# A change to a kernel

A Trainium2 kernel in raw Bass. Each change is traced through the code before it is run; then its result is given, and at the end why.

## The inputs

From the reference program:

~~~python
kernel_name = 'mk_conv_preact_d1_conv_nchw192_ee3bb5'
~~~

The reference program's inputs, by name, type and shape:

~~~text
x: float32 [8, 192, 128, 128]
L0_conv_Wi: float32 [64, 192]
L0_conv_bi: float32 [64]
L0_conv_W_ih: float32 [192, 64]
L0_conv_W_hh: float32 [192, 64]
L0_conv_b_ih: float32 [192]
L0_conv_b_hh: float32 [192]
L0_conv_Wo: float32 [192, 64]
L0_conv_bo: float32 [192]
~~~

## The kernel

This version passes the check below.

~~~python
import concourse.bass as bass
from concourse import mybir
from contextlib import ExitStack
def gru_scan_2d_kernel(nc: bass.Bass, x, wi_t, bi, w_ih_t, w_hh_t, b_ih, b_hh, wo_t, bo,
                       avg_part, sel_low, sel_high_a, sel_high_b, out):
    fp32 = mybir.dt.float32
    ALU = mybir.AluOpType
    ACT = mybir.ActivationFunctionType
    B, C, HH, WW = x.shape
    D = wi_t.shape[1]
    P = 128
    GROUPS = 32
    EPS = 1e-5
    PX = HH * WW
    PAIRS = B // 2
    T = WW
    N = HH
    N2 = 2 * N
    TILE = 512
    TILES = PX // TILE
    XSLOTS = 4
    OSLOTS = 2
    CLOW = P
    CHIGH = C - CLOW
    SPART = C * PX // P
    CHUNK = 768
    CPI = SPART // CHUNK
    BNF = CHUNK // 2
    NSTAT = 2 * CPI
    UN = 4
    N_WEIGHT_LOADS = 6 + 2 * (5 + 3 * 4)
    assert CPI * UN == T and CHIGH == D == 64 and HH == WW == P
    x_px = x.rearrange("b c h w -> b c (h w)")
    out_px = out.rearrange("b c h w -> b c (h w)")
    x_flat = x.rearrange("b c h w -> b (c h w)").rearrange("b (p m) -> b p m", p=P)
    ctx = ExitStack()
    with ctx:
        def sb(name, shape, dt=fp32):
            return ctx.enter_context(nc.sbuf_tensor(name, shape, dt))
        def sem(name):
            return ctx.enter_context(nc.semaphore(name))
        seq = sb("seq", [P, PX])
        hsum = sb("hsum", [P, PX])
        xt = sb("xt", [P, XSLOTS, 3, TILE])
        ot = sb("ot", [P, OSLOTS, 3, TILE])
        sx = sb("sx", [P, 2, CHUNK])
        bn = sb("bn", [P, 2, NSTAT * 6])
        h = sb("h", [P, 2, 2, N2])
        r = sb("r", [P, 2, N2])
        z = sb("z", [P, 2, N2])
        t1 = sb("t1", [P, 2, N2])
        t2 = sb("t2", [P, 2, N2])
        n = sb("n", [P, 2, N2])
        d = sb("d", [P, 2, N2])
        e = sb("e", [P, 2, N2])
        wi_low = sb("wi_low", [P, D])
        wi_high = sb("wi_high", [P, P])
        wa = sb("wa", [P, D])
        wb = sb("wb", [P, D])
        wc = sb("wc", [P, P])
        wx = sb("wx", [P, 3, P])
        wh = sb("wh", [P, 3, P])
        wo_a = sb("wo_a", [P, P])
        wo_b = sb("wo_b", [P, P])
        wo_c = sb("wo_c", [P, P])
        s_avg = sb("s_avg", [P, P])
        s_low = sb("s_low", [P, P])
        s_ha = sb("s_ha", [P, P])
        s_hb = sb("s_hb", [P, P])
        bih = sb("bih", [P, 3])
        bhh = sb("bhh", [P, 3])
        brz = sb("brz", [P, 2])
        bi2 = sb("bi2", [P, 1])
        bo_low = sb("bo_low", [P, 1])
        bo_high = sb("bo_high", [P, 1])
        mv = sb("mv", [P, 2, 2])
        sm = sb("sm", [P, 12, 3])
        bseq = sb("bseq", [P, 1])
        spare = sb("spare", [P, 16])
        bank = [ctx.enter_context(nc.psum_tensor(f"bank{i}", [P, TILE], fp32)) for i in range(8)]
        rx_ps = [bank[0], bank[3]]
        hn_ps = [bank[1], bank[4]]
        z_ps = [bank[2], bank[5]]
        fin_ps = [bank[0:3], bank[3:6]]
        proj_ps = bank[6:8]
        stat_ps = bank[6]
        w_loaded = sem("w_loaded")
        w_zeroed = sem("w_zeroed")
        w_ready = sem("w_ready")
        x_loaded = [sem(f"x_loaded{i}") for i in range(XSLOTS)]
        x_finished = sem("x_finished")
        out_stored = [sem(f"out_stored{i}") for i in range(OSLOTS)]
        sx_loaded = [sem(f"sx_loaded{i}") for i in range(2)]
        sx_used = [sem(f"sx_used{i}") for i in range(2)]
        stat_dve = sem("stat_dve")
        stat_pe = sem("stat_pe")
        stat_sd = sem("stat_sd")
        seq_ready = sem("seq_ready")
        proj_ready = sem("proj_ready")
        fin_ready = sem("fin_ready")
        pre_r = [sem(f"pre_r{c}") for c in range(2)]
        pre_n = [sem(f"pre_n{c}") for c in range(2)]
        pre_z = [sem(f"pre_z{c}") for c in range(2)]
        r_ready = [sem(f"r_ready{c}") for c in range(2)]
        z_ready = [sem(f"z_ready{c}") for c in range(2)]
        t1_ready = [sem(f"t1_ready{c}") for c in range(2)]
        t2_ready = [sem(f"t2_ready{c}") for c in range(2)]
        n_ready = [sem(f"n_ready{c}") for c in range(2)]
        d_ready = [sem(f"d_ready{c}") for c in range(2)]
        e_ready = [sem(f"e_ready{c}") for c in range(2)]
        h_ready = [sem(f"h_ready{c}") for c in range(2)]
        h_added = [sem(f"h_added{c}") for c in range(2)]
        hsum_zeroed = sem("hsum_zeroed")
        H1 = T + 1
        NSD = 17
        NSP = 3
        seq_hw = seq[:, :].rearrange("p (h w) -> p h w", w=WW)
        hsum_hw = hsum[:, :].rearrange("p (h w) -> p h w", w=WW)
        def pixels(view, c, back, t):
            s = (T - 1) - t if back else t
            if c == 0:
                return view[:, :, bass.ds(s, 1)].rearrange("p h w -> p (h w)")
            return view[:, bass.ds(s, 1), :].rearrange("p h w -> p (h w)")
        block = ctx.enter_context(nc.Block())
        @block.sync
        def _(sp):
            loads = [(wi_low[:, :], wi_t[0:CLOW, :]), (s_avg[:, :], avg_part), (s_low[:, :], sel_low),
                     (s_ha[:, :], sel_high_a), (s_hb[:, :], sel_high_b)]
            bo_col = bo.rearrange("(c o) -> c o", o=1)
            bi_col = bi.rearrange("(c o) -> c o", o=1)
            loads.append((bo_low[:, :], bo_col[0:CLOW, :]))
            sp.wait_ge(w_zeroed, 1)
            for k in range(2):
                half = slice(k * D, (k + 1) * D)
                loads += [(wi_high[half, half], wi_t[CLOW:C, :]),
                          (wo_c[half, half], wo_t[:, CLOW:C]),
                          ((wo_a, wo_b)[k][half, :], wo_t[:, 0:CLOW]),
                          (bi2[half, :], bi_col),
                          (bo_high[half, :], bo_col[CLOW:C, :])]
                for g in range(3):
                    loads += [(wx[half, g, half], w_ih_t[:, g * D:(g + 1) * D]),
                              (wh[half, g, half], w_hh_t[:, g * D:(g + 1) * D]),
                              (bih[half, g:g + 1], b_ih.rearrange("(c o) -> c o", o=1)[g * D:(g + 1) * D, :]),
                              (bhh[half, g:g + 1], b_hh.rearrange("(c o) -> c o", o=1)[g * D:(g + 1) * D, :])]
            assert len(loads) == N_WEIGHT_LOADS
            for dst, src in loads:
                sp.dma_start(dst, src).then_inc(w_loaded, 16)
            def load_stats(pair):
                with sp.Fori(0, CPI) as i:
                    for a in range(2):
                        sp.wait_ge(sx_used[a], 1 + CPI * pair + i)
                        src = x_flat[bass.ds(2 * pair + a, 1), :, bass.ds(i * CHUNK, CHUNK)]
                        sp.dma_start(sx[:, a, :], src.rearrange("b p m -> (b p) m")).then_inc(sx_loaded[a], 16)
            def load_x(pair, i, s):
                img = 2 * pair
                px = bass.ds((i + s) * TILE, TILE)
                def src(k, lo, hi):
                    return x_px[bass.ds(img + k, 1), lo:hi, px].rearrange("b c n -> (b c) n")
                sp.dma_start(xt[:, s, 0, :], src(0, 0, CLOW)).then_inc(x_loaded[s], 16)
                sp.dma_start(xt[:, s, 1, :], src(1, 0, CLOW)).then_inc(x_loaded[s], 16)
                sp.dma_start(xt[0:D, s, 2, :], src(0, CLOW, C)).then_inc(x_loaded[s], 16)
                sp.dma_start(xt[D:P, s, 2, :], src(1, CLOW, C)).then_inc(x_loaded[s], 16)
            def pair_loads(g, stats):
                for s in range(XSLOTS):
                    sp.wait_ge(x_finished, TILES * g + s + 1)
                    load_x(g, 0, s)
                with sp.Fori(1, TILES // XSLOTS) as j:
                    i = j * XSLOTS
                    for s in range(XSLOTS):
                        sp.wait_ge(proj_ready, TILES * g + i + s - XSLOTS + 1)
                        load_x(g, i, s)
                if stats:
                    load_stats(g + 1)
                for s in range(XSLOTS):
                    sp.wait_ge(proj_ready, TILES * g + TILES - XSLOTS + s + 1)
                    load_x(g, 0, s)
                with sp.Fori(1, TILES // XSLOTS) as j:
                    i = j * XSLOTS
                    for s in range(XSLOTS):
                        sp.wait_ge(x_finished, TILES * g + i + s + 1)
                        load_x(g, i, s)
            load_stats(0)
            with sp.Fori(0, PAIRS - 1) as g:
                pair_loads(g, True)
            pair_loads(PAIRS - 1, False)
        @block.gpsimd
        def _(pool):
            for w in (wi_high, wo_a, wo_b, wo_c, wx):
                pool.memset(w[:], 0.0)
            pool.memset(wh[:], 0.0).then_inc(w_zeroed, 1)
            with pool.Fori(0, PAIRS) as g:
                with pool.Fori(0, T // 2) as j:
                    t0 = j * 2
                    pool.wait_ge(hsum_zeroed, g + 1)
                    for u in range(2):
                        for c in range(2):
                            pool.wait_ge(h_ready[c], H1 * g + t0 + u + 2)
                            pool.wait_ge(h_added[1 - c], 1 + T * g + t0 + u + c)
                            for back in range(2):
                                px = pixels(hsum_hw, c, back, t0 + u)
                                ins = pool.tensor_tensor(px, px, h[:, c, (u + 1) % 2, back * N:(back + 1) * N],
                                                         ALU.add)
                            ins.then_inc(h_added[c], 1)
        @block.scalar
        def _(act):
            with act.Fori(0, PAIRS) as g:
                act.wait_ge(stat_dve, NSD * g + 6)
                act.activation(sm[:, 1, :], sm[:, 0, :], ACT.Sqrt).then_inc(stat_sd, 1)
                act.wait_ge(stat_dve, NSD * g + NSD)
                with act.Fori(0, TILES // 2) as j:
                    i = j * 2
                    for s in range(2):
                        act.wait_ge(proj_ready, TILES * g + i + s + 1)
                        act.activation(seq[:, bass.ds((i + s) * TILE, TILE)], proj_ps[s][:, :], ACT.Identity,
                                       bias=bseq[:, 0:1]).then_inc(seq_ready, 1)
                with act.Fori(0, T) as t:
                    for c in range(2):
                        act.wait_ge(pre_r[c], T * g + t + 1)
                        act.activation(r[:, c, :], rx_ps[c][:, 0:N2], ACT.Sigmoid, bias=brz[:, 0:1])\
                           .then_inc(r_ready[c], 1)
                        act.wait_ge(pre_z[c], T * g + t + 1)
                        act.activation(z[:, c, :], z_ps[c][:, 0:N2], ACT.Sigmoid, bias=brz[:, 1:2])\
                           .then_inc(z_ready[c], 1)
                        act.wait_ge(t2_ready[c], 1 + T * g + t + 1)
                        act.activation(n[:, c, :], t2[:, c, :], ACT.Tanh, bias=bih[:, 2:3])\
                           .then_inc(n_ready[c], 1)
                def store(i, s):
                    act.wait_ge(x_finished, XSLOTS + TILES * g + i + s + 1)
                    px = bass.ds((i + s) * TILE, TILE)
                    def dst(k, lo, hi):
                        return out_px[bass.ds(2 * g + k, 1), lo:hi, px].rearrange("b c n -> (b c) n")
                    act.dma_start(dst(0, 0, CLOW), ot[:, s, 0, :]).then_inc(out_stored[s], 16)
                    act.dma_start(dst(1, 0, CLOW), ot[:, s, 1, :]).then_inc(out_stored[s], 16)
                    act.dma_start(dst(0, CLOW, C), ot[0:D, s, 2, :]).then_inc(out_stored[s], 16)
                    act.dma_start(dst(1, CLOW, C), ot[D:P, s, 2, :]).then_inc(out_stored[s], 16)
                with act.Fori(0, TILES // OSLOTS) as j:
                    i = j * OSLOTS
                    for s in range(OSLOTS):
                        store(i, s)
            for s in range(OSLOTS):
                act.wait_ge(out_stored[s], 64 * (PAIRS * TILES // OSLOTS + 1))
        @block.tensor
        def _(pe):
            pe.wait_ge(w_loaded, 16 * N_WEIGHT_LOADS)
            pe.wait_ge(w_ready, 4)
            with pe.Fori(0, PAIRS) as g:
                pe.wait_ge(stat_dve, NSD * g + 2)
                pe.matmul(stat_ps[:, 0:2], s_avg[:, :], mv[:, :, 0], start=True, stop=True).then_inc(stat_pe, 1)
                pe.wait_ge(stat_dve, NSD * g + 5)
                pe.matmul(stat_ps[:, 8:10], s_low[:, :], mv[:, 0, :], start=True, stop=True)
                pe.matmul(stat_ps[:, 10:12], s_low[:, :], mv[:, 1, :], start=True, stop=True)
                pe.matmul(stat_ps[:, 12:14], s_ha[:, :], mv[:, 0, :], start=True, stop=False)
                pe.matmul(stat_ps[:, 12:14], s_hb[:, :], mv[:, 1, :], start=False, stop=True).then_inc(stat_pe, 1)
                pe.wait_ge(stat_dve, NSD * g + 13)
                pe.matmul(stat_ps[:, 16:17], wi_high[:, :], sm[:, 8, 2:3], start=True, stop=False,
                          skip_group_check=True)
                pe.matmul(stat_ps[0:D, 16:17], wi_low[:, :], sm[:, 8, 0:1], start=False, stop=True,
                          skip_group_check=True)
                pe.matmul(stat_ps[D:P, 16:17], wi_low[:, :], sm[:, 8, 1:2], start=False, stop=True,
                          skip_group_check=True).then_inc(stat_pe, 1)
                with pe.Fori(0, TILES // XSLOTS) as j:
                    i = j * XSLOTS
                    pe.wait_ge(stat_dve, NSD * g + NSD)
                    pe.wait_ge(x_finished, XSLOTS + TILES * g)
                    for s in range(XSLOTS):
                        pe.wait_ge(x_loaded[s], 64 * (2 * (TILES // XSLOTS) * g + 1) + 16 * i)
                        pe.wait_ge(seq_ready, TILES * g + i + s + 1)
                        ps = proj_ps[s % 2]
                        pe.matmul(ps[:, :], wc[:, :], xt[:, s, 2, :], start=True, stop=False, skip_group_check=True)
                        pe.matmul(ps[0:D, :], wa[:, :], xt[:, s, 0, :], start=False, stop=True,
                                  skip_group_check=True)
                        pe.matmul(ps[D:P, :], wb[:, :], xt[:, s, 1, :], start=False, stop=True,
                                  skip_group_check=True).then_inc(proj_ready, 1)
                with pe.Fori(0, T // 2) as j:
                    t0 = j * 2
                    pe.wait_ge(seq_ready, 2 + TILES * (g + 1))
                    for u in range(2):
                        t = t0 + u
                        for c in range(2):
                            rx, hn, zz = rx_ps[c], hn_ps[c], z_ps[c]
                            def x_part(ps, col, gate, start):
                                for back in range(2):
                                    pe.matmul(ps[:, col + back * N:col + (back + 1) * N], wx[:, gate, :],
                                              pixels(seq_hw, c, back, t), start=start and back == 0, stop=False,
                                              skip_group_check=True)
                            pe.wait_ge(z_ready[c], 1 + T * g + t)
                            x_part(zz, 0, 1, True)
                            pe.wait_ge(t2_ready[c], 1 + T * g + t)
                            x_part(rx, 0, 0, True)
                            x_part(rx, N2, 2, False)
                            pe.wait_ge(h_ready[c], H1 * g + t + 1)
                            hc = h[:, c, u, :]
                            pe.matmul(rx[:, 0:N2], wh[:, 0, :], hc, start=False, stop=True,
                                      skip_group_check=True).then_inc(pre_r[c], 1)
                            pe.matmul(hn[:, 0:N2], wh[:, 2, :], hc, start=True, stop=True,
                                      skip_group_check=True).then_inc(pre_n[c], 1)
                            pe.matmul(zz[:, 0:N2], wh[:, 1, :], hc, start=False, stop=True,
                                      skip_group_check=True).then_inc(pre_z[c], 1)
                with pe.Fori(0, TILES // 2) as j:
                    i = j * 2
                    for c in range(2):
                        pe.wait_ge(h_added[c], 1 + T * (g + 1))
                    for s in range(2):
                        pe.wait_ge(x_finished, XSLOTS - 1 + TILES * g + i + s)
                        hs = hsum[:, bass.ds((i + s) * TILE, TILE)]
                        pe.matmul(fin_ps[s][0][:, :], wo_a[:, :], hs, start=True, stop=True)
                        pe.matmul(fin_ps[s][1][:, :], wo_b[:, :], hs, start=True, stop=True)
                        pe.matmul(fin_ps[s][2][:, :], wo_c[:, :], hs, start=True, stop=True).then_inc(fin_ready, 1)
        @block.vector
        def _(dve):
            tokens = [(x_finished, XSLOTS), (seq_ready, 2), (fin_ready, 1)] + [(o, 64) for o in out_stored]
            for c in range(2):
                tokens += [(s, 1) for s in (h_added[c], z_ready[c], t2_ready[c], sx_used[c])]
            for k, (token, count) in enumerate(tokens):
                dve.memset(spare[:, k:k + 1], 0.0).then_inc(token, count)
            dve.wait_ge(w_loaded, 16 * N_WEIGHT_LOADS)
            dve.tensor_tensor(brz[:, :], bih[:, 0:2], bhh[:, 0:2], ALU.add).then_inc(w_ready, 1)
            dve.tensor_scalar(wo_a[:, :], wo_a[:, :], 0.25, None, ALU.mult).then_inc(w_ready, 1)
            dve.tensor_scalar(wo_b[:, :], wo_b[:, :], 0.25, None, ALU.mult).then_inc(w_ready, 1)
            dve.tensor_scalar(wo_c[:, :], wo_c[:, :], 0.25, None, ALU.mult).then_inc(w_ready, 1)
            def chunk_stats(pair, i, a):
                dve.wait_ge(sx_loaded[a], 16 * (CPI * pair + i + 1))
                for k in range(2):
                    ins = dve.bn_stats(bn[:, a, :].rearrange("p (s k) -> p s k", k=12)[:, bass.ds(i, 1), 6 * k:6 * k + 6]
                                       .rearrange("p s k -> p (s k)"), sx[:, a, k * BNF:(k + 1) * BNF])
                ins.then_inc(sx_used[a], 1)
            def scan(g, stats):
                with dve.Fori(0, T // UN) as i:
                    for u in range(UN):
                        t = UN * i + u
                        for c in range(2):
                            old, new = h[:, c, u % 2, :], h[:, c, (u + 1) % 2, :]
                            k = T * g + t + 1
                            dve.wait_ge(pre_n[c], k)
                            dve.wait_ge(r_ready[c], k)
                            dve.scalar_tensor_tensor(out=t1[:, c, :], in0=hn_ps[c][:, 0:N2],
                                                     scalar=bhh[:, 2:3], in1=r[:, c, :], op0=ALU.add,
                                                     op1=ALU.mult).then_inc(t1_ready[c], 1)
                            dve.wait_ge(t1_ready[c], k)
                            dve.tensor_tensor(t2[:, c, :], rx_ps[c][:, N2:2 * N2], t1[:, c, :], ALU.add)\
                               .then_inc(t2_ready[c], 1)
                            if stats and u == 1:
                                chunk_stats(g + 1, i, c)
                            dve.wait_ge(n_ready[c], k)
                            dve.tensor_tensor(d[:, c, :], old, n[:, c, :], ALU.subtract).then_inc(d_ready[c], 1)
                            dve.wait_ge(z_ready[c], k + 1)
                            dve.wait_ge(d_ready[c], k)
                            dve.tensor_tensor(e[:, c, :], z[:, c, :], d[:, c, :], ALU.mult).then_inc(e_ready[c], 1)
                            dve.wait_ge(e_ready[c], k)
                            dve.wait_ge(h_added[c], T * g + t)
                            dve.tensor_tensor(new, n[:, c, :], e[:, c, :], ALU.add).then_inc(h_ready[c], 1)
            def stat_chain(g):
                base = NSD * g
                def done(k):
                    dve.wait_ge(stat_dve, base + k)
                for c in range(2):
                    dve.wait_ge(h_added[c], 1 + T * g)
                    dve.wait_ge(sx_used[c], 1 + CPI * (g + 1))
                    dve.memset(h[:, c, 0, :], 0.0).then_inc(h_ready[c], 1)
                for a in range(2):
                    dve.bn_aggr(mv[:, a, :], bn[:, a, :]).then_inc(stat_dve, 1)
                done(2)
                dve.wait_ge(stat_pe, NSP * g + 1)
                dve.tensor_tensor(sm[:, 2, 0:2], mv[:, :, 0], stat_ps[:, 0:2], ALU.subtract).then_inc(stat_dve, 1)
                done(3)
                dve.tensor_tensor(sm[:, 3, 0:2], sm[:, 2, 0:2], sm[:, 2, 0:2], ALU.mult).then_inc(stat_dve, 1)
                done(4)
                dve.tensor_tensor(mv[:, :, 1], mv[:, :, 1], sm[:, 3, 0:2], ALU.add).then_inc(stat_dve, 1)
                dve.wait_ge(stat_pe, NSP * g + 2)
                chan = stat_ps[:, 8:14].rearrange("p (i k) -> p i k", k=2)
                dve.tensor_scalar(sm[:, 0, :], chan[:, :, 1], EPS, None, ALU.add).then_inc(stat_dve, 1)
                dve.tensor_copy(sm[:, 4, :], chan[:, :, 0]).then_inc(stat_dve, 1)
                dve.wait_ge(stat_sd, g + 1)
                dve.reciprocal(sm[:, 5, :], sm[:, 1, :]).then_inc(stat_dve, 1)
                done(8)
                dve.tensor_tensor(sm[:, 6, :], sm[:, 5, :], sm[:, 5, :], ALU.mult).then_inc(stat_dve, 1)
                done(9)
                dve.tensor_tensor(sm[:, 7, :], sm[:, 6, :], sm[:, 0, :], ALU.mult).then_inc(stat_dve, 1)
                done(10)
                dve.tensor_scalar(sm[:, 10, :], sm[:, 7, :], -0.5, 1.5, ALU.mult, ALU.add).then_inc(stat_dve, 1)
                done(11)
                dve.tensor_tensor(sm[:, 11, :], sm[:, 5, :], sm[:, 10, :], ALU.mult).then_inc(stat_dve, 1)
                done(12)
                dve.scalar_tensor_tensor(out=sm[:, 8, :], in0=sm[:, 4, :], scalar=-1.0, in1=sm[:, 11, :],
                                         op0=ALU.mult, op1=ALU.mult).then_inc(stat_dve, 1)
                dve.tensor_scalar(wa[:, :], wi_low[:, :], sm[:, 11, 0:1], None, ALU.mult).then_inc(stat_dve, 1)
                dve.tensor_scalar(wb[:, :], wi_low[:, :], sm[:, 11, 1:2], None, ALU.mult).then_inc(stat_dve, 1)
                dve.tensor_scalar(wc[:, :], wi_high[:, :], sm[:, 11, 2:3], None, ALU.mult).then_inc(stat_dve, 1)
                dve.wait_ge(stat_pe, NSP * g + 3)
                dve.tensor_tensor(bseq[:, :], stat_ps[:, 16:17], bi2[:, :], ALU.add).then_inc(stat_dve, 1)
                dve.wait_ge(fin_ready, 1 + TILES * g)
                dve.memset(hsum[:, :], 0.0).then_inc(hsum_zeroed, 1)
            def finish(g):
                with dve.Fori(0, TILES // XSLOTS) as j:
                    i = j * XSLOTS
                    for s in range(XSLOTS):
                        o = s % OSLOTS
                        dve.wait_ge(x_loaded[s], 64 * ((2 * g + 1) * (TILES // XSLOTS) + 1) + 16 * i)
                        if s < OSLOTS:
                            dve.wait_ge(out_stored[o], 64 * ((TILES // OSLOTS) * g + 1) + 32 * i)
                        else:
                            dve.wait_ge(out_stored[o], 64 * ((TILES // OSLOTS) * g + 2) + 32 * i)
                        dve.wait_ge(fin_ready, 1 + TILES * g + i + s + 1)
                        for k in range(3):
                            ins = dve.scalar_tensor_tensor(
                                out=ot[:, o, k, :], in0=fin_ps[s % 2][k][:, :],
                                scalar=(bo_low if k < 2 else bo_high)[:, 0:1], in1=xt[:, s, k, :],
                                op0=ALU.add, op1=ALU.add)
                        ins.then_inc(x_finished, 1)
            with dve.Fori(0, CPI) as i:
                for a in range(2):
                    chunk_stats(0, i, a)
            with dve.Fori(0, PAIRS - 1) as g:
                stat_chain(g)
                scan(g, True)
                finish(g)
            stat_chain(PAIRS - 1)
            scan(PAIRS - 1, False)
            finish(PAIRS - 1)
def kernel(x, L0_conv_Wi, L0_conv_bi, L0_conv_W_ih, L0_conv_W_hh, L0_conv_b_ih, L0_conv_b_hh, L0_conv_Wo, L0_conv_bo):
    import numpy as np
    import concourse.bacc as bacc
    from concourse.bass_utils import run_bass_kernel_spmd
    part = np.arange(128) // 4
    chan = np.arange(192) // 6
    share = np.float32(0.25)
    avg_part = (part[:, None] == part[None, :]).astype(np.float32) * share
    sel = (part[:, None] == chan[None, :]).astype(np.float32) * share
    sel_high_a = np.zeros((128, 128), np.float32)
    sel_high_b = np.zeros((128, 128), np.float32)
    sel_high_a[:, 0:64] = sel[:, 128:192]
    sel_high_b[:, 64:128] = sel[:, 128:192]
    arrays = {
        "x": np.ascontiguousarray(x),
        "wi_t": np.ascontiguousarray(np.asarray(L0_conv_Wi).T),
        "bi": np.ascontiguousarray(L0_conv_bi),
        "w_ih_t": np.ascontiguousarray(np.asarray(L0_conv_W_ih).T),
        "w_hh_t": np.ascontiguousarray(np.asarray(L0_conv_W_hh).T),
        "b_ih": np.ascontiguousarray(L0_conv_b_ih),
        "b_hh": np.ascontiguousarray(L0_conv_b_hh),
        "wo_t": np.ascontiguousarray(np.asarray(L0_conv_Wo).T),
        "bo": np.ascontiguousarray(L0_conv_bo),
        "avg_part": avg_part,
        "sel_low": np.ascontiguousarray(sel[:, 0:128]),
        "sel_high_a": sel_high_a,
        "sel_high_b": sel_high_b,
    }
    nc = bacc.Bacc("TRN2", target_bir_lowering=False, num_devices=1)
    args = [nc.dram_tensor(name, a.shape, mybir.dt.from_np(a.dtype), kind="ExternalInput").ap()
            for name, a in arrays.items()]
    out = nc.dram_tensor("out", arrays["x"].shape, mybir.dt.float32, kind="ExternalOutput").ap()
    gru_scan_2d_kernel(nc, *args, out)
    return run_bass_kernel_spmd(nc, [arrays], core_ids=[0]).results[0]["out"]
~~~

## The check

Each version is built for the chip and then run in the instruction-level simulator with its race detector on. The run must end, and the outputs must be finite and agree with the reference within bounds. A version can fail by a data race, a semaphore race, a deadlock, NaN or inf, wrong values, a read of memory that it has not written, or a refusal by the build. The simulator fills memory that was never written with NaN and refuses most reads of bytes that still belong to an earlier tile.

## Change 1, to the kernel above

~~~diff
--- before.py
+++ after.py
@@ -4,6 +4,7 @@
 def gru_scan_2d_kernel(nc: bass.Bass, x, wi_t, bi, w_ih_t, w_hh_t, b_ih, b_hh, wo_t, bo,
                        avg_part, sel_low, sel_high_a, sel_high_b, out):
     fp32 = mybir.dt.float32
+    fp16 = mybir.dt.float16
     ALU = mybir.AluOpType
     ACT = mybir.ActivationFunctionType
     B, C, HH, WW = x.shape
@@ -28,6 +29,7 @@
     BNF = CHUNK // 2
     NSTAT = 2 * CPI
     UN = 4
+    PRO = SPART // (3 * TILE)
     N_WEIGHT_LOADS = 6 + 2 * (5 + 3 * 4)
     assert CPI * UN == T and CHIGH == D == 64 and HH == WW == P
     x_px = x.rearrange("b c h w -> b c (h w)")
@@ -39,7 +41,8 @@
             return ctx.enter_context(nc.sbuf_tensor(name, shape, dt))
         def sem(name):
             return ctx.enter_context(nc.semaphore(name))
-        seq = sb("seq", [P, PX])
+        seq_hi = sb("seq_hi", [P, PX], fp16)
+        seq_lo = sb("seq_lo", [P, PX], fp16)
         hsum = sb("hsum", [P, PX])
         xt = sb("xt", [P, XSLOTS, 3, TILE])
         ot = sb("ot", [P, OSLOTS, 3, TILE])
@@ -51,15 +54,20 @@
         t1 = sb("t1", [P, 2, N2])
         t2 = sb("t2", [P, 2, N2])
         n = sb("n", [P, 2, N2])
-        d = sb("d", [P, 2, N2])
-        e = sb("e", [P, 2, N2])
+        w = sb("w", [P, 2, N2])
+        v = sb("v", [P, 2, N2])
+        u_n = t1
+        h_hi = sb("h_hi", [P, 2, N2], fp16)
+        h_lo = sb("h_lo", [P, 2, N2], fp16)
         wi_low = sb("wi_low", [P, D])
         wi_high = sb("wi_high", [P, P])
         wa = sb("wa", [P, D])
         wb = sb("wb", [P, D])
         wc = sb("wc", [P, P])
-        wx = sb("wx", [P, 3, P])
-        wh = sb("wh", [P, 3, P])
+        w_parts = sb("w_parts", [P, 4, 3, P], fp16)
+        wx_hi, wx_lo, wh_hi, wh_lo = (w_parts[:, k] for k in range(4))
+        w_gru = hsum[:, 0:2 * 3 * P].rearrange("p (k g m) -> p k g m", k=2, g=3)
+        wx, wh = w_gru[:, 0], w_gru[:, 1]
         wo_a = sb("wo_a", [P, P])
         wo_b = sb("wo_b", [P, P])
         wo_c = sb("wo_c", [P, P])
@@ -69,14 +77,14 @@
         s_hb = sb("s_hb", [P, P])
         bih = sb("bih", [P, 3])
         bhh = sb("bhh", [P, 3])
-        brz = sb("brz", [P, 2])
+        brz = sb("brz", [P, 3])
         bi2 = sb("bi2", [P, 1])
         bo_low = sb("bo_low", [P, 1])
         bo_high = sb("bo_high", [P, 1])
         mv = sb("mv", [P, 2, 2])
         sm = sb("sm", [P, 12, 3])
         bseq = sb("bseq", [P, 1])
-        spare = sb("spare", [P, 16])
+        spare = sb("spare", [P, 32])
         bank = [ctx.enter_context(nc.psum_tensor(f"bank{i}", [P, TILE], fp32)) for i in range(8)]
         rx_ps = [bank[0], bank[3]]
         hn_ps = [bank[1], bank[4]]
@@ -106,15 +114,23 @@
         t1_ready = [sem(f"t1_ready{c}") for c in range(2)]
         t2_ready = [sem(f"t2_ready{c}") for c in range(2)]
         n_ready = [sem(f"n_ready{c}") for c in range(2)]
-        d_ready = [sem(f"d_ready{c}") for c in range(2)]
-        e_ready = [sem(f"e_ready{c}") for c in range(2)]
+        w_gate_ready = [sem(f"w_gate_ready{c}") for c in range(2)]
+        v_ready = [sem(f"v_ready{c}") for c in range(2)]
+        u_ready = [sem(f"u_ready{c}") for c in range(2)]
         h_ready = [sem(f"h_ready{c}") for c in range(2)]
+        hi_ready = [sem(f"hi_ready{c}") for c in range(2)]
+        lo_ready = [sem(f"lo_ready{c}") for c in range(2)]
+        SPLITS = [T + 1, T]
+        hi_seq_ready = sem("hi_seq_ready")
+        pro_loaded = [sem(f"pro_loaded{i}") for i in range(XSLOTS)]
+        pro_used = [sem(f"pro_used{i}") for i in range(XSLOTS)]
         h_added = [sem(f"h_added{c}") for c in range(2)]
         hsum_zeroed = sem("hsum_zeroed")
         H1 = T + 1
         NSD = 17
         NSP = 3
-        seq_hw = seq[:, :].rearrange("p (h w) -> p h w", w=WW)
+        seq_hi_hw = seq_hi[:, :].rearrange("p (h w) -> p h w", w=WW)
+        seq_lo_hw = seq_lo[:, :].rearrange("p (h w) -> p h w", w=WW)
         hsum_hw = hsum[:, :].rearrange("p (h w) -> p h w", w=WW)
         def pixels(view, c, back, t):
             s = (T - 1) - t if back else t
@@ -148,7 +164,7 @@
             def load_stats(pair):
                 with sp.Fori(0, CPI) as i:
                     for a in range(2):
-                        sp.wait_ge(sx_used[a], 1 + CPI * pair + i)
+                        sp.wait_ge(sx_used[a], 1 + CPI * (pair - 1) + i)
                         src = x_flat[bass.ds(2 * pair + a, 1), :, bass.ds(i * CHUNK, CHUNK)]
                         sp.dma_start(sx[:, a, :], src.rearrange("b p m -> (b p) m")).then_inc(sx_loaded[a], 16)
             def load_x(pair, i, s):
@@ -179,41 +195,65 @@
                     for s in range(XSLOTS):
                         sp.wait_ge(x_finished, TILES * g + i + s + 1)
                         load_x(g, i, s)
-            load_stats(0)
+            with sp.Fori(0, PRO // 2) as j:
+                for s in range(XSLOTS):
+                    sp.wait_ge(pro_used[s], 1 + j)
+                    src = x_flat[s // 2:s // 2 + 1, :, bass.ds((2 * j + s % 2) * 3 * TILE, 3 * TILE)]
+                    sp.dma_start(xt[:, s, :, :].rearrange("p k n -> p (k n)"), src.rearrange("b p m -> (b p) m"))\
+                      .then_inc(pro_loaded[s], 16)
+            for s in range(XSLOTS):
+                sp.wait_ge(pro_used[s], 1 + PRO // 2)
             with sp.Fori(0, PAIRS - 1) as g:
                 pair_loads(g, True)
             pair_loads(PAIRS - 1, False)
         @block.gpsimd
         def _(pool):
-            for w in (wi_high, wo_a, wo_b, wo_c, wx):
-                pool.memset(w[:], 0.0)
-            pool.memset(wh[:], 0.0).then_inc(w_zeroed, 1)
+            for weight in (wi_high, wo_a, wo_b, wo_c):
+                pool.memset(weight[:], 0.0)
+            pool.memset(w_gru, 0.0).then_inc(w_zeroed, 1)
+            def make_v(g, t, u, c):
+                pool.wait_ge(z_ready[c], 1 + T * g + t + 1)
+                pool.wait_ge(h_ready[c], H1 * g + t + 1)
+                pool.tensor_tensor(v[:, c, :], z[:, c, :], h[:, c, u, :], ALU.mult).then_inc(v_ready[c], 1)
+            def add_h(g, t, u, c):
+                pool.wait_ge(h_ready[c], H1 * g + t + 2)
+                pool.wait_ge(h_added[1 - c], 1 + T * g + t + c)
+                for back in range(2):
+                    px = pixels(hsum_hw, c, back, t)
+                    ins = pool.tensor_tensor(px, px, h[:, c, (u + 1) % 2, back * N:(back + 1) * N], ALU.add)
+                ins.then_inc(h_added[c], 1)
+            def step(g, t, u, first=False):
+                make_v(g, t, u, 0)
+                if not first:
+                    add_h(g, t - 1, (u + 1) % 2, 1)
+                make_v(g, t, u, 1)
+                add_h(g, t, u, 0)
             with pool.Fori(0, PAIRS) as g:
-                with pool.Fori(0, T // 2) as j:
-                    t0 = j * 2
-                    pool.wait_ge(hsum_zeroed, g + 1)
+                make_v(g, 0, 0, 0)
+                make_v(g, 0, 0, 1)
+                pool.wait_ge(hsum_zeroed, TILES * (g + 1))
+                add_h(g, 0, 0, 0)
+                step(g, 1, 1)
+                with pool.Fori(1, T // 2) as j:
                     for u in range(2):
-                        for c in range(2):
-                            pool.wait_ge(h_ready[c], H1 * g + t0 + u + 2)
-                            pool.wait_ge(h_added[1 - c], 1 + T * g + t0 + u + c)
-                            for back in range(2):
-                                px = pixels(hsum_hw, c, back, t0 + u)
-                                ins = pool.tensor_tensor(px, px, h[:, c, (u + 1) % 2, back * N:(back + 1) * N],
-                                                         ALU.add)
-                            ins.then_inc(h_added[c], 1)
+                        step(g, 2 * j + u, u)
+                add_h(g, T - 1, 1, 1)
         @block.scalar
         def _(act):
             with act.Fori(0, PAIRS) as g:
                 act.wait_ge(stat_dve, NSD * g + 6)
                 act.activation(sm[:, 1, :], sm[:, 0, :], ACT.Sqrt).then_inc(stat_sd, 1)
+                act.preload_act_table(ACT.Sigmoid)
                 act.wait_ge(stat_dve, NSD * g + NSD)
                 with act.Fori(0, TILES // 2) as j:
-                    i = j * 2
                     for s in range(2):
-                        act.wait_ge(proj_ready, TILES * g + i + s + 1)
-                        act.activation(seq[:, bass.ds((i + s) * TILE, TILE)], proj_ps[s][:, :], ACT.Identity,
-                                       bias=bseq[:, 0:1]).then_inc(seq_ready, 1)
-                with act.Fori(0, T) as t:
+                        act.wait_ge(proj_ready, TILES * g + 2 * j + s + 1)
+                        act.activation(seq_hi[:, bass.ds((2 * j + s) * TILE, TILE)], proj_ps[s][:, :], ACT.Identity,
+                                       bias=bseq[:, 0:1]).then_inc(hi_seq_ready, 1)
+                def split_h(t, u, c):
+                    act.wait_ge(h_ready[c], H1 * g + t + 2)
+                    act.activation(h_hi[:, c, :], h[:, c, (u + 1) % 2, :], ACT.Copy).then_inc(hi_ready[c], 1)
+                def step(t, u, first=False):
                     for c in range(2):
                         act.wait_ge(pre_r[c], T * g + t + 1)
                         act.activation(r[:, c, :], rx_ps[c][:, 0:N2], ACT.Sigmoid, bias=brz[:, 0:1])\
@@ -221,9 +261,20 @@
                         act.wait_ge(pre_z[c], T * g + t + 1)
                         act.activation(z[:, c, :], z_ps[c][:, 0:N2], ACT.Sigmoid, bias=brz[:, 1:2])\
                            .then_inc(z_ready[c], 1)
+                        if c == 1:
+                            split_h(t, u, 0)
+                        elif not first:
+                            split_h(t - 1, (u + 1) % 2, 1)
+                        act.activation(w[:, c, :], z_ps[c][:, 0:N2], ACT.Sigmoid, bias=brz[:, 2:3], scale=-1.0)\
+                           .then_inc(w_gate_ready[c], 1)
                         act.wait_ge(t2_ready[c], 1 + T * g + t + 1)
                         act.activation(n[:, c, :], t2[:, c, :], ACT.Tanh, bias=bih[:, 2:3])\
                            .then_inc(n_ready[c], 1)
+                step(0, 0, first=True)
+                step(1, 1)
+                with act.Fori(1, T // 2) as j:
+                    for u in range(2):
+                        step(2 * j + u, u)
                 def store(i, s):
                     act.wait_ge(x_finished, XSLOTS + TILES * g + i + s + 1)
                     px = bass.ds((i + s) * TILE, TILE)
@@ -242,7 +293,7 @@
         @block.tensor
         def _(pe):
             pe.wait_ge(w_loaded, 16 * N_WEIGHT_LOADS)
-            pe.wait_ge(w_ready, 4)
+            pe.wait_ge(w_ready, 9)
             with pe.Fori(0, PAIRS) as g:
                 pe.wait_ge(stat_dve, NSD * g + 2)
                 pe.matmul(stat_ps[:, 0:2], s_avg[:, :], mv[:, :, 0], start=True, stop=True).then_inc(stat_pe, 1)
@@ -279,23 +330,27 @@
                         for c in range(2):
                             rx, hn, zz = rx_ps[c], hn_ps[c], z_ps[c]
                             def x_part(ps, col, gate, start):
-                                for back in range(2):
-                                    pe.matmul(ps[:, col + back * N:col + (back + 1) * N], wx[:, gate, :],
-                                              pixels(seq_hw, c, back, t), start=start and back == 0, stop=False,
-                                              skip_group_check=True)
-                            pe.wait_ge(z_ready[c], 1 + T * g + t)
+                                for k, (wt, parts) in enumerate(((wx_hi, (seq_hi_hw, seq_lo_hw)), (wx_lo, (seq_hi_hw,)))):
+                                    for view in parts:
+                                        for back in range(2):
+                                            pe.matmul(ps[:, col + back * N:col + (back + 1) * N], wt[:, gate, :],
+                                                      pixels(view, c, back, t), stop=False, skip_group_check=True,
+                                                      start=start and k == 0 and view is seq_hi_hw and back == 0)
+                            pe.wait_ge(w_gate_ready[c], 1 + T * g + t)
                             x_part(zz, 0, 1, True)
                             pe.wait_ge(t2_ready[c], 1 + T * g + t)
                             x_part(rx, 0, 0, True)
                             x_part(rx, N2, 2, False)
-                            pe.wait_ge(h_ready[c], H1 * g + t + 1)
-                            hc = h[:, c, u, :]
-                            pe.matmul(rx[:, 0:N2], wh[:, 0, :], hc, start=False, stop=True,
-                                      skip_group_check=True).then_inc(pre_r[c], 1)
-                            pe.matmul(hn[:, 0:N2], wh[:, 2, :], hc, start=True, stop=True,
-                                      skip_group_check=True).then_inc(pre_n[c], 1)
-                            pe.matmul(zz[:, 0:N2], wh[:, 1, :], hc, start=False, stop=True,
-                                      skip_group_check=True).then_inc(pre_z[c], 1)
+                            h_sets = ((rx, 0, pre_r, False), (hn, 2, pre_n, True), (zz, 1, pre_z, False))
+                            pe.wait_ge(hi_ready[c], SPLITS[c] * g + t + 1)
+                            for ps, gate, _, start in h_sets:
+                                for wt in (wh_lo, wh_hi):
+                                    pe.matmul(ps[:, 0:N2], wt[:, gate, :], h_hi[:, c, :], stop=False,
+                                              start=start and wt is wh_lo, skip_group_check=True)
+                            pe.wait_ge(lo_ready[c], SPLITS[c] * g + t + 1)
+                            for ps, gate, ready, _ in h_sets:
+                                pe.matmul(ps[:, 0:N2], wh_hi[:, gate, :], h_lo[:, c, :], start=False, stop=True,
+                                          skip_group_check=True).then_inc(ready[c], 1)
                 with pe.Fori(0, TILES // 2) as j:
                     i = j * 2
                     for c in range(2):
@@ -310,53 +365,72 @@
         def _(dve):
             tokens = [(x_finished, XSLOTS), (seq_ready, 2), (fin_ready, 1)] + [(o, 64) for o in out_stored]
             for c in range(2):
-                tokens += [(s, 1) for s in (h_added[c], z_ready[c], t2_ready[c], sx_used[c])]
+                tokens += [(s, 1) for s in (h_added[c], z_ready[c], w_gate_ready[c], t2_ready[c], sx_used[c])]
+            tokens += [(s, 1) for s in pro_used]
             for k, (token, count) in enumerate(tokens):
                 dve.memset(spare[:, k:k + 1], 0.0).then_inc(token, count)
             dve.wait_ge(w_loaded, 16 * N_WEIGHT_LOADS)
-            dve.tensor_tensor(brz[:, :], bih[:, 0:2], bhh[:, 0:2], ALU.add).then_inc(w_ready, 1)
+            dve.tensor_tensor(brz[:, 0:2], bih[:, 0:2], bhh[:, 0:2], ALU.add).then_inc(w_ready, 1)
             dve.tensor_scalar(wo_a[:, :], wo_a[:, :], 0.25, None, ALU.mult).then_inc(w_ready, 1)
             dve.tensor_scalar(wo_b[:, :], wo_b[:, :], 0.25, None, ALU.mult).then_inc(w_ready, 1)
             dve.tensor_scalar(wo_c[:, :], wo_c[:, :], 0.25, None, ALU.mult).then_inc(w_ready, 1)
+            dve.tensor_copy(wx_hi, wx).then_inc(w_ready, 1)
+            dve.tensor_copy(wh_hi, wh).then_inc(w_ready, 1)
+            dve.wait_ge(w_ready, 6)
+            dve.tensor_tensor(wx_lo, wx, wx_hi, ALU.subtract).then_inc(w_ready, 1)
+            dve.tensor_tensor(wh_lo, wh, wh_hi, ALU.subtract).then_inc(w_ready, 1)
+            dve.tensor_scalar(brz[:, 2:3], brz[:, 1:2], -1.0, None, ALU.mult).then_inc(w_ready, 1)
             def chunk_stats(pair, i, a):
-                dve.wait_ge(sx_loaded[a], 16 * (CPI * pair + i + 1))
+                dve.wait_ge(sx_loaded[a], 16 * (CPI * (pair - 1) + i + 1))
                 for k in range(2):
                     ins = dve.bn_stats(bn[:, a, :].rearrange("p (s k) -> p s k", k=12)[:, bass.ds(i, 1), 6 * k:6 * k + 6]
                                        .rearrange("p s k -> p (s k)"), sx[:, a, k * BNF:(k + 1) * BNF])
                 ins.then_inc(sx_used[a], 1)
             def scan(g, stats):
-                with dve.Fori(0, T // UN) as i:
+                def split_h(t, u, c):
+                    dve.wait_ge(hi_ready[c], SPLITS[c] * g + t + 2)
+                    dve.tensor_tensor(h_lo[:, c, :], h[:, c, (u + 1) % 2, :], h_hi[:, c, :], ALU.subtract)\
+                       .then_inc(lo_ready[c], 1)
+                def step(i, t, u, first=False):
+                    for c in range(2):
+                        k = T * g + t + 1
+                        dve.wait_ge(pre_n[c], k)
+                        dve.wait_ge(r_ready[c], k)
+                        dve.scalar_tensor_tensor(out=t1[:, c, :], in0=hn_ps[c][:, 0:N2], scalar=bhh[:, 2:3],
+                                                 in1=r[:, c, :], op0=ALU.add, op1=ALU.mult).then_inc(t1_ready[c], 1)
+                        dve.wait_ge(t1_ready[c], k)
+                        dve.tensor_tensor(t2[:, c, :], rx_ps[c][:, N2:2 * N2], t1[:, c, :], ALU.add)\
+                           .then_inc(t2_ready[c], 1)
+                        if c == 1:
+                            split_h(t, u % 2, 0)
+                        elif not first:
+                            split_h(t - 1, (u + 1) % 2, 1)
+                        if stats and u == 1:
+                            chunk_stats(g + 1, i, c)
+                        dve.wait_ge(n_ready[c], k)
+                        dve.wait_ge(w_gate_ready[c], k + 1)
+                        dve.wait_ge(t2_ready[c], k + 1)
+                        dve.tensor_tensor(u_n[:, c, :], w[:, c, :], n[:, c, :], ALU.mult).then_inc(u_ready[c], 1)
+                        dve.wait_ge(u_ready[c], k)
+                        dve.wait_ge(v_ready[c], k)
+                        dve.wait_ge(h_added[c], T * g + t)
+                        dve.tensor_tensor(h[:, c, (u + 1) % 2, :], u_n[:, c, :], v[:, c, :], ALU.add)\
+                           .then_inc(h_ready[c], 1)
+                for t in range(UN):
+                    step(0, t, t, first=t == 0)
+                with dve.Fori(1, T // UN) as i:
                     for u in range(UN):
-                        t = UN * i + u
-                        for c in range(2):
-                            old, new = h[:, c, u % 2, :], h[:, c, (u + 1) % 2, :]
-                            k = T * g + t + 1
-                            dve.wait_ge(pre_n[c], k)
-                            dve.wait_ge(r_ready[c], k)
-                            dve.scalar_tensor_tensor(out=t1[:, c, :], in0=hn_ps[c][:, 0:N2],
-                                                     scalar=bhh[:, 2:3], in1=r[:, c, :], op0=ALU.add,
-                                                     op1=ALU.mult).then_inc(t1_ready[c], 1)
-                            dve.wait_ge(t1_ready[c], k)
-                            dve.tensor_tensor(t2[:, c, :], rx_ps[c][:, N2:2 * N2], t1[:, c, :], ALU.add)\
-                               .then_inc(t2_ready[c], 1)
-                            if stats and u == 1:
-                                chunk_stats(g + 1, i, c)
-                            dve.wait_ge(n_ready[c], k)
-                            dve.tensor_tensor(d[:, c, :], old, n[:, c, :], ALU.subtract).then_inc(d_ready[c], 1)
-                            dve.wait_ge(z_ready[c], k + 1)
-                            dve.wait_ge(d_ready[c], k)
-                            dve.tensor_tensor(e[:, c, :], z[:, c, :], d[:, c, :], ALU.mult).then_inc(e_ready[c], 1)
-                            dve.wait_ge(e_ready[c], k)
-                            dve.wait_ge(h_added[c], T * g + t)
-                            dve.tensor_tensor(new, n[:, c, :], e[:, c, :], ALU.add).then_inc(h_ready[c], 1)
+                        step(i, UN * i + u, u)
             def stat_chain(g):
                 base = NSD * g
                 def done(k):
                     dve.wait_ge(stat_dve, base + k)
                 for c in range(2):
                     dve.wait_ge(h_added[c], 1 + T * g)
-                    dve.wait_ge(sx_used[c], 1 + CPI * (g + 1))
+                    dve.wait_ge(sx_used[c], 1 + CPI * g)
                     dve.memset(h[:, c, 0, :], 0.0).then_inc(h_ready[c], 1)
+                    dve.memset(h_hi[:, c, :], 0.0).then_inc(hi_ready[c], 1)
+                    dve.memset(h_lo[:, c, :], 0.0).then_inc(lo_ready[c], 1)
                 for a in range(2):
                     dve.bn_aggr(mv[:, a, :], bn[:, a, :]).then_inc(stat_dve, 1)
                 done(2)
@@ -388,8 +462,16 @@
                 dve.tensor_scalar(wc[:, :], wi_high[:, :], sm[:, 11, 2:3], None, ALU.mult).then_inc(stat_dve, 1)
                 dve.wait_ge(stat_pe, NSP * g + 3)
                 dve.tensor_tensor(bseq[:, :], stat_ps[:, 16:17], bi2[:, :], ALU.add).then_inc(stat_dve, 1)
-                dve.wait_ge(fin_ready, 1 + TILES * g)
-                dve.memset(hsum[:, :], 0.0).then_inc(hsum_zeroed, 1)
+            def project(g):
+                with dve.Fori(0, TILES // 2) as j:
+                    for s in range(2):
+                        dve.wait_ge(hi_seq_ready, TILES * g + 2 * j + s + 1)
+                        px = bass.ds((2 * j + s) * TILE, TILE)
+                        dve.scalar_tensor_tensor(out=seq_lo[:, px], in0=proj_ps[s][:, :], scalar=bseq[:, 0:1],
+                                                 in1=seq_hi[:, px], op0=ALU.add, op1=ALU.subtract)\
+                           .then_inc(seq_ready, 1)
+                        dve.wait_ge(fin_ready, 1 + TILES * g)
+                        dve.memset(hsum[:, px], 0.0).then_inc(hsum_zeroed, 1)
             def finish(g):
                 with dve.Fori(0, TILES // XSLOTS) as j:
                     i = j * XSLOTS
@@ -407,14 +489,24 @@
                                 scalar=(bo_low if k < 2 else bo_high)[:, 0:1], in1=xt[:, s, k, :],
                                 op0=ALU.add, op1=ALU.add)
                         ins.then_inc(x_finished, 1)
-            with dve.Fori(0, CPI) as i:
-                for a in range(2):
-                    chunk_stats(0, i, a)
+            with dve.Fori(0, PRO // 2) as j:
+                for s in range(XSLOTS):
+                    dve.wait_ge(pro_loaded[s], 16 * (j + 1))
+                    flat = xt[:, s, :, :].rearrange("p k n -> p (k n)")
+                    per = 3 * TILE // BNF
+                    for k in range(per):
+                        ins = dve.bn_stats(bn[:, s // 2, bass.ds((2 * j + s % 2) * 6 * per + 6 * k, 6)],
+                                           flat[:, k * BNF:(k + 1) * BNF])
+                    ins.then_inc(pro_used[s], 1)
+            for s in range(XSLOTS):
+                dve.wait_ge(pro_used[s], 1 + PRO // 2)
             with dve.Fori(0, PAIRS - 1) as g:
                 stat_chain(g)
+                project(g)
                 scan(g, True)
                 finish(g)
             stat_chain(PAIRS - 1)
+            project(PAIRS - 1)
             scan(PAIRS - 1, False)
             finish(PAIRS - 1)
 def kernel(x, L0_conv_Wi, L0_conv_bi, L0_conv_W_ih, L0_conv_W_hh, L0_conv_b_ih, L0_conv_b_hh, L0_conv_Wo, L0_conv_bo):
~~~

### Trace

1. Hunks in order.
- Constants: adds `fp16`, and `PRO` = 24576/1536 = 16.
- Buffers: `seq` becomes `seq_hi`/`seq_lo` in fp16. `d`/`e` become `w`/`v`, `u_n` aliases `t1`, and `h_hi`/`h_lo` are new. `w_parts` holds the fp16 weights, fp32 `wx`/`wh` become views of `hsum[:, 0:768]`, `brz` gets 3 columns and `spare` 32.
- Semaphores: adds `w_gate_ready`, `v_ready`, `u_ready`, `hi_ready`, `lo_ready`, `hi_seq_ready`, `pro_loaded`, `pro_used`.
- SP: first-pair statistics load through `xt`, and `load_stats` counts shift by one pair.
- Pool: computes `v = z*h` and delays the c=1 add.
- ACT: writes `seq_hi`, `h_hi` and `w`. A table preload is added.
- PE: three fp16 products per gate, and `w_ready` 9.
- DVE: weight split, `h_lo`, new gate algebra, `project`, statistics prologue.

2. Space. Large buffers: 65536+65536+24576+12288+6144+3072+4096 = 181248. Seven gate buffers add 14336 and `h_hi`/`h_lo` 2048. Weights add 1792+3072+1536+2048 = 8448, and the small ones about 340. The total is about 206420 of about 212,800 bytes, so it fits. `spare` needs 3+2+10+4 = 19 columns of 32.

3. Weights in `hsum`. Pool zeroes `w_gru` and increments `w_zeroed`; SP waits for it and loads the diagonal blocks. DVE waits for `w_loaded`, then copies to `wx_hi`, `wh_hi`. `w_ready` runs 1 (brz), 4 (wo), 6 (copies), 8 (lo parts), 9 (negated bias). The subtracts follow `dve.wait_ge(w_ready, 6)`, which also covers `brz[:, 1:2]`. Can `dve.memset(hsum[:, px])` overtake those reads? It follows `hi_seq_ready`, which needs PE's projection, and PE waited for 9. Every fp32 weight read is complete by then.

4. Statistics prologue. Trip j=0, s=0: SP waits `pro_used[0]` ≥ 1 (token), loads image 0 columns 0..1535; DVE waits 16 and writes `bn` 0..23. Trip j=7, s=3: image 1, chunk 15, columns 23040..24575, `bn` 360..383; the row has 64*6 = 384. Each piece is 384 elements, as before. SP then waits for 9 = 1+8 before `load_x` reuses `xt`.

5. Shifted counts. Pair 1 loads wait `sx_used` ≥ 1+0+i and DVE waits `16*(i+1)`. `stat_chain(0)` asks 1 (token); `stat_chain(1)` asks 33 = 1+32 chunks from scan 0. These agree.

6. Projection. ACT reads bank 6/7 and writes `seq_hi`; DVE waits `hi_seq_ready`, computes `(ps + bseq) - seq_hi`, and increments `seq_ready`. PE for tile 2 waits `seq_ready` ≥ 3, two tokens plus tile 0, so both readers of bank 6 are finished. ACT on tile k+1 and DVE on tile k use different banks. Zeroing increments 32 times per pair, and Pool waits `TILES * (g + 1)`.

7. PSUM flags. `x_part(zz, 0, 1, True)` starts only with wx_hi, seq_hi, back 0. Back 1 finds clear bits and overwrites, then two products add. `x_part(rx, N2, 2, False)` writes columns whose bits the rx start cleared. The Trainium skill's PSUM page says a start clears the whole bank over the quadrants written, and all 128 partitions are written here. hn starts at `wh_lo`, then adds twice. All three `pre_*` increments sit on the final h_lo matmuls, so pre_r, pre_n and pre_z cover every write in their bank.

8. Bank reuse. Both `z` and `w` read `z_ps`; PE now waits `w_gate_ready[c]` ≥ 1+T*g+t, whose producer is the later ACT read. rx and hn are guarded by `t2_ready`, after t1 and r. No two engines meet in one bank.

9. Split counts. For c=0 a pair has one memset plus 128 splits = 129; for c=1 one memset plus 127 = 128, because the last is never made. `SPLITS = [T + 1, T]` matches. Second pair, t=0: thresholds 130 and 129, which are exactly the memsets. DVE's split wait is +t+2. Can the memset and an ACT increment mix? DVE has waited for every ACT split before the next memset, so they cannot.

10. Split buffers. At t=1, c=0, ACT uses `split_h(0, 0, 1)`, reading h index 1 = h_1. DVE uses the same parity; at t=4 (u=0) c=0 it reads index 0 = h_4. Overwriting `h_hi` needs `h_ready`, which needs `pre_n`, issued after all h_hi matmuls. Overwriting `h_lo`: `hi_ready` comes from ACT after its wait on `pre_z`, PE's last h_lo read.

11. Gate algebra. `w` = sigmoid(-ps - b) = 1-z, `u_n = w*n`, `v = z*h`; their sum is the GRU update. `u_n` overwrites `t1`: DVE waits `t2_ready` ≥ k+1, so t2's read is finished. The sum waits `u_ready` and `v_ready`. The next `t1` needs `pre_n`, which depends on the new h.

12. Pool. t=0: both v's, zero wait, add c=0. t=1: v(1,0), add(0,c=1), v(1,1), add(1,c=0). The last trip ends with `add_h(g, T - 1, 1, 1)`, so both `h_added` gain 128. Overwriting h_{t-1} at step t waits `h_added` ≥ T*g+t, i.e. adds through t-2, and v(t-1) was already awaited. v's own buffer is rewritten only after `h_ready` t+1.

13. Does a cycle arise? z(t,0) needs lo of h_t[0], made in DVE step t-1, c=1, after t2 and ACT's split. That split needs h_t[0], hence v(t-1,0), which Pool issued earlier. z(t,1) needs lo of h_t[1], made in DVE step t, c=0, before its wait for v(t,0). add(t-1,1) needs v(t-1,1), earlier on Pool. At t=127 the same order holds and nothing waits for the missing c=1 split. The graph moves strictly forward.

14. End of pair. `h_hi`, `h_lo` and `h[:, c, 0]` are cleared after `h_added` ≥ 1+T*g. ACT's last read of h_T[0] was awaited through `hi_ready`, and PE's h_lo read through `w_gate_ready`.

15. Legality and precision. PE gets fp16 on both sides; PSUM writes stay fp32; Pool touches only SBUF. Only the lo*lo product is dropped, a relative loss near 2^-22. `preload_act_table` has its definition outside the printed lines; its placement after the Sqrt is sensible.

16. Weighing. No fault was found. The riskiest new access is ACT/DVE rewriting `h_hi`/`h_lo` beside PE's reads, closed by `act.wait_ge(h_ready[c], H1 * g + t + 2)` and ACT's earlier `pre_z` wait. The version is expected to pass.

Verdict before the run: it passes the check (chance of passing: 85 in 100).

### Result

The version passed the check.

## Why change 1 passed

A near version failed with a data race:

~~~text
RaceCondition: Single-core race (core 0)
READ(bn) without proper synchronization with prior op WRITE(bn) which is DVE instruction #141, but this READ is only synchronized with DVE instructions through #140.
Prior Instruction I-1656 : DVE BNStats out=[dt.float32@bn_set:R[DVE_tmp_1665][[768, 128], [1, 6]]] in=[dt.float32@xt_set:[[6144, 128], [1, 384]]] 
Current Instruction I-1804 : DVE BNStatsAggregate out=[dt.float32@mv_set:[[4, 128], [1, 2]]] in=[dt.float32@bn_set:[[768, 128], [1, 384]]]  update:S[stat_dve]++1
~~~

From that version to this one:

~~~diff
--- before.py
+++ after.py
@@ -232,5 +232,5 @@
                 make_v(g, 0, 0, 0)
                 make_v(g, 0, 0, 1)
-                pool.wait_ge(hsum_zeroed, g + 1)
+                pool.wait_ge(hsum_zeroed, TILES * (g + 1))
                 add_h(g, 0, 0, 0)
                 step(g, 1, 1)
@@ -463,6 +463,4 @@
                 dve.wait_ge(stat_pe, NSP * g + 3)
                 dve.tensor_tensor(bseq[:, :], stat_ps[:, 16:17], bi2[:, :], ALU.add).then_inc(stat_dve, 1)
-                dve.wait_ge(fin_ready, 1 + TILES * g)
-                dve.memset(hsum[:, :], 0.0).then_inc(hsum_zeroed, 1)
             def project(g):
                 with dve.Fori(0, TILES // 2) as j:
@@ -473,4 +471,6 @@
                                                  in1=seq_hi[:, px], op0=ALU.add, op1=ALU.subtract)\
                            .then_inc(seq_ready, 1)
+                        dve.wait_ge(fin_ready, 1 + TILES * g)
+                        dve.memset(hsum[:, px], 0.0).then_inc(hsum_zeroed, 1)
             def finish(g):
                 with dve.Fori(0, TILES // XSLOTS) as j:
@@ -499,4 +499,6 @@
                                            flat[:, k * BNF:(k + 1) * BNF])
                     ins.then_inc(pro_used[s], 1)
+            for s in range(XSLOTS):
+                dve.wait_ge(pro_used[s], 1 + PRO // 2)
             with dve.Fori(0, PAIRS - 1) as g:
                 stat_chain(g)
~~~

The easiest place to break is the handover from the statistics prologue to the first `dve.bn_aggr(mv[:, a, :], bn[:, a, :])`. The original kernel ordered it by `dve.wait_ge(sx_used[c], 1 + CPI * (g + 1))`, 33 for the first pair. The change shifts that to `1 + CPI * g`, which is 1 for the first pair, met by the startup token alone. The first pair's `bn` is now written in the `pro_loaded` loop, whose last instruction per slot increments `pro_used[s]`.

The line that keeps it right is `dve.wait_ge(pro_used[s], 1 + PRO // 2)` over four slots: one token plus 8 trips, so 9. The near version lacks it on DVE, and its run reports BNStatsAggregate reading `bn` after a BNStats from `xt_set` that wrote it, "only synchronized with DVE instructions through #140" while the write is #141. SP has the same wait, but that orders no DVE read.

The rule comes from the message, and the Trainium skill's VectorE page agrees: the DRAIN does not make a same-engine read-after-write safe. That page also says one intervening DVE op removed the stale read, and `h`, `h_hi` and `h_lo` memsets stand in between here, so a stale value on the chip was not run. Later pairs keep the `sx_used` wait, 33 for the second.

The trace in hindsight. The forecast was right. The deciding handover was not closed, however. Step 4 names only SP's wait for 9, and step 5 notes that `stat_chain(0)` asks `sx_used` for 1, the token, without asking what then orders the first `bn_aggr` after the prologue's writes; DVE's own `pro_used` wait is never quoted. Steps 3 and 6 to 14 close the weight views, projection, split counts, Pool order and clears with lines that hold on recount. Step 15 left `preload_act_table` to lines not printed; the pass shows that the build and simulator accept it there.

To carry over. When a change moves the producer of a buffer to a new semaphore and lowers the old wait to its startup token, check that the reading engine itself has a wait that covers the new semaphore's final count, even when it is also the writer (then an explicit drain serves too).
